# Closer stagger of the four batches through the middle stage of a two-layer transformer kernel

A Trainium2 kernel in raw Bass, reviewed for correctness before it was run.

## The reference

~~~python
import numpy as np
import jax
import jax.numpy as jnp
def _softmax(x, axis=-1):
    return jax.nn.softmax(x, axis=axis)
def _gelu(x):
    return jax.nn.gelu(x, approximate=True)
def _silu(x):
    return jax.nn.silu(x)
def _sigmoid(x):
    return jax.nn.sigmoid(x)
def _layernorm(x, axis=-1, eps=1e-05):
    m = jnp.mean(x, axis=axis, keepdims=True)
    v = jnp.var(x, axis=axis, keepdims=True)
    return (x - m) / jnp.sqrt(v + eps)
def _scatter_add(tgt, idx, src, axis=0):
    return tgt.at[idx].add(src)
def _segment_sum(src, seg, n):
    return jax.ops.segment_sum(src, seg, n)
kernel_name = 'mk_seq_postln_d2_jaxref_r8_32e182'
def setup_inputs(seed: int=0):
    np.random.seed(seed)
    _w = jnp.asarray
    def _L0_attn_setup():
        import jax, jax.numpy as jnp
        import numpy as np
        B, S, D, H = (2, 256, 128, 16)
        HD = D // H
        FF = 512
        NUM_ITERS = 8
        DT = 0.1
        LN_EPS = 1e-05
        def _ln(x, g, b):
            m = jnp.mean(x, axis=-1, keepdims=True)
            v = jnp.var(x, axis=-1, keepdims=True)
            return (x - m) * jax.lax.rsqrt(v + LN_EPS) * g + b
        def _forward(x, qkv_w, qkv_b, out_w, out_b, g_attn, b_attn, g1, b1, g2, b2, w_ctx, w_x, b_inl, ff_w1, ff_b1, ff_w2, ff_b2):
            b, s, d = x.shape
            xn = _ln(x, g_attn, b_attn)
            qkv = (xn @ qkv_w + qkv_b).reshape(b, s, 3, H, HD)
            qkv = jnp.transpose(qkv, (2, 0, 3, 1, 4))
            q, k, v = (qkv[0], qkv[1], qkv[2])
            scores = jnp.einsum('bhqd,bhkd->bhqk', q, k) / np.sqrt(HD).astype(np.float32)
            causal = jnp.triu(jnp.ones((s, s), dtype=bool), 1)
            scores = jnp.where(causal[None, None], -jnp.inf, scores)
            attn_w = jax.nn.softmax(scores, axis=-1)
            attn = jnp.einsum('bhqk,bhkd->bhqd', attn_w, v)
            attn = jnp.transpose(attn, (0, 2, 1, 3)).reshape(b, s, d)
            attn = attn @ out_w + out_b
            x = x + attn
            ctx = attn.reshape(b * s, d)
            xs = _ln(x, g1, b1).reshape(b * s, d)
            vs = jnp.zeros_like(xs)
            def step(carry, _):
                xs, vs = carry
                u = jnp.tanh(ctx @ w_ctx + xs @ w_x + b_inl)
                vn = vs + DT * (u - xs - vs)
                xn_ = xs + DT * vn
                return ((xn_, vn), None)
            (xs, vs), _ = jax.lax.scan(step, (xs, vs), None, length=NUM_ITERS)
            x = x + xs.reshape(b, s, d)
            h = _ln(x, g2, b2)
            h = jax.nn.gelu(h @ ff_w1 + ff_b1, approximate=False)
            x = x + (h @ ff_w2 + ff_b2)
            return x
        key = jax.random.key(seed)
        ks = jax.random.split(key, 16)
        def xav(k, shape):
            lim = np.sqrt(6.0 / (shape[0] + shape[1]))
            return jax.random.uniform(k, shape, minval=-lim, maxval=lim, dtype=jnp.float32)
        return {'x': jax.random.normal(ks[0], (B, S, D), dtype=jnp.float32), 'qkv_w': xav(ks[1], (D, 3 * D)), 'qkv_b': jnp.zeros((3 * D,), jnp.float32), 'out_w': xav(ks[2], (D, D)), 'out_b': jnp.zeros((D,), jnp.float32), 'g_attn': jnp.ones((D,), jnp.float32), 'b_attn': jnp.zeros((D,), jnp.float32), 'g1': jnp.ones((D,), jnp.float32), 'b1': jnp.zeros((D,), jnp.float32), 'g2': jnp.ones((D,), jnp.float32), 'b2': jnp.zeros((D,), jnp.float32), 'w_ctx': xav(ks[3], (D, D)), 'w_x': xav(ks[4], (D, D)), 'b_inl': jnp.zeros((D,), jnp.float32), 'ff_w1': xav(ks[5], (D, FF)), 'ff_b1': jnp.zeros((FF,), jnp.float32), 'ff_w2': xav(ks[6], (FF, D)), 'ff_b2': jnp.zeros((D,), jnp.float32)}
    _L0_attn_in = _L0_attn_setup()
    def _L0_ffn_setup():
        import jax, jax.numpy as jnp
        import numpy as np
        R = 64
        key = jax.random.key(seed)
        k1, k2, k3 = jax.random.split(key, 3)
        B, S, D_IN, D_OUT = (8, 512, 128, 128)
        x = jax.random.normal(k1, (B, S, D_IN), dtype=jnp.float32)
        weight = jax.random.normal(k2, (D_OUT, D_IN), dtype=jnp.float32) * (1.0 / np.sqrt(D_IN))
        disha = jax.random.normal(k3, (R, D_OUT), dtype=jnp.float32) * 0.01
        return {'x': x, 'weight': weight, 'disha': disha}
    _L0_ffn_in = _L0_ffn_setup()
    def _L1_attn_setup():
        import jax, jax.numpy as jnp
        import numpy as np
        B, S, E, H = (4, 256, 128, 16)
        HD = E // H
        key = jax.random.key(seed)
        ks = jax.random.split(key, 5)
        scale = 1.0 / np.sqrt(E)
        x = jax.random.normal(ks[0], (B, S, E), dtype=jnp.float32)
        Wqkv = jax.random.uniform(ks[1], (E, 3 * E), dtype=jnp.float32, minval=-scale, maxval=scale)
        bqkv = jax.random.uniform(ks[2], (3 * E,), dtype=jnp.float32, minval=-scale, maxval=scale)
        Wout = jax.random.uniform(ks[3], (E, E), dtype=jnp.float32, minval=-scale, maxval=scale)
        bout = jax.random.uniform(ks[4], (E,), dtype=jnp.float32, minval=-scale, maxval=scale)
        return {'x': x, 'Wqkv': Wqkv, 'bqkv': bqkv, 'Wout': Wout, 'bout': bout}
    _L1_attn_in = _L1_attn_setup()
    def _L1_ffn_setup():
        import jax, jax.numpy as jnp
        import numpy as np
        HIDDEN = 128
        INTER = 512
        key = jax.random.key(seed)
        k1, k2, k3, k4, k5 = jax.random.split(key, 5)
        hidden_states = jax.random.normal(k1, (4, 256, HIDDEN), dtype=jnp.float32)
        W1 = jax.random.normal(k2, (HIDDEN, INTER), dtype=jnp.float32) * (1.0 / np.sqrt(HIDDEN))
        b1 = jax.random.normal(k3, (INTER,), dtype=jnp.float32) * 0.02
        W2 = jax.random.normal(k4, (INTER, HIDDEN), dtype=jnp.float32) * (1.0 / np.sqrt(INTER))
        b2 = jax.random.normal(k5, (HIDDEN,), dtype=jnp.float32) * 0.02
        return {'hidden_states': hidden_states, 'W1': W1, 'b1': b1, 'W2': W2, 'b2': b2}
    _L1_ffn_in = _L1_ffn_setup()
    _d = {'L0_attn_x': _L0_attn_in['x'], 'L0_attn_qkv_w': _L0_attn_in['qkv_w'], 'L0_attn_qkv_b': _L0_attn_in['qkv_b'], 'L0_attn_out_w': _L0_attn_in['out_w'], 'L0_attn_out_b': _L0_attn_in['out_b'], 'L0_attn_g_attn': _L0_attn_in['g_attn'], 'L0_attn_b_attn': _L0_attn_in['b_attn'], 'L0_attn_g1': _L0_attn_in['g1'], 'L0_attn_b1': _L0_attn_in['b1'], 'L0_attn_g2': _L0_attn_in['g2'], 'L0_attn_b2': _L0_attn_in['b2'], 'L0_attn_w_ctx': _L0_attn_in['w_ctx'], 'L0_attn_w_x': _L0_attn_in['w_x'], 'L0_attn_b_inl': _L0_attn_in['b_inl'], 'L0_attn_ff_w1': _L0_attn_in['ff_w1'], 'L0_attn_ff_b1': _L0_attn_in['ff_b1'], 'L0_attn_ff_w2': _L0_attn_in['ff_w2'], 'L0_attn_ff_b2': _L0_attn_in['ff_b2'], 'L0_ffn_weight': _L0_ffn_in['weight'], 'L0_ffn_disha': _L0_ffn_in['disha'], 'L1_attn_Wqkv': _L1_attn_in['Wqkv'], 'L1_attn_bqkv': _L1_attn_in['bqkv'], 'L1_attn_Wout': _L1_attn_in['Wout'], 'L1_attn_bout': _L1_attn_in['bout'], 'L1_ffn_W1': _L1_ffn_in['W1'], 'L1_ffn_b1': _L1_ffn_in['b1'], 'L1_ffn_W2': _L1_ffn_in['W2'], 'L1_ffn_b2': _L1_ffn_in['b2']}
    _x0 = _d['L0_attn_x']
    _d['L0_attn_x'] = jax.random.normal(jax.random.fold_in(jax.random.key(seed), 1), (4, 1024, 128), dtype=_x0.dtype)
    del _x0
    return _d
def reference(L0_attn_x, L0_attn_qkv_w, L0_attn_qkv_b, L0_attn_out_w, L0_attn_out_b, L0_attn_g_attn, L0_attn_b_attn, L0_attn_g1, L0_attn_b1, L0_attn_g2, L0_attn_b2, L0_attn_w_ctx, L0_attn_w_x, L0_attn_b_inl, L0_attn_ff_w1, L0_attn_ff_b1, L0_attn_ff_w2, L0_attn_ff_b2, L0_ffn_weight, L0_ffn_disha, L1_attn_Wqkv, L1_attn_bqkv, L1_attn_Wout, L1_attn_bout, L1_ffn_W1, L1_ffn_b1, L1_ffn_W2, L1_ffn_b2):
    def _L0_attn_ref(x, qkv_w, qkv_b, out_w, out_b, g_attn, b_attn, g1, b1, g2, b2, w_ctx, w_x, b_inl, ff_w1, ff_b1, ff_w2, ff_b2):
        import jax, jax.numpy as jnp
        import numpy as np
        B, S, D, H = (2, 256, 128, 16)
        HD = D // H
        FF = 512
        NUM_ITERS = 8
        DT = 0.1
        LN_EPS = 1e-05
        def _ln(x, g, b):
            m = jnp.mean(x, axis=-1, keepdims=True)
            v = jnp.var(x, axis=-1, keepdims=True)
            return (x - m) * jax.lax.rsqrt(v + LN_EPS) * g + b
        def _forward(x, qkv_w, qkv_b, out_w, out_b, g_attn, b_attn, g1, b1, g2, b2, w_ctx, w_x, b_inl, ff_w1, ff_b1, ff_w2, ff_b2):
            b, s, d = x.shape
            xn = _ln(x, g_attn, b_attn)
            qkv = (xn @ qkv_w + qkv_b).reshape(b, s, 3, H, HD)
            qkv = jnp.transpose(qkv, (2, 0, 3, 1, 4))
            q, k, v = (qkv[0], qkv[1], qkv[2])
            scores = jnp.einsum('bhqd,bhkd->bhqk', q, k) / np.sqrt(HD).astype(np.float32)
            causal = jnp.triu(jnp.ones((s, s), dtype=bool), 1)
            scores = jnp.where(causal[None, None], -jnp.inf, scores)
            attn_w = jax.nn.softmax(scores, axis=-1)
            attn = jnp.einsum('bhqk,bhkd->bhqd', attn_w, v)
            attn = jnp.transpose(attn, (0, 2, 1, 3)).reshape(b, s, d)
            attn = attn @ out_w + out_b
            x = x + attn
            ctx = attn.reshape(b * s, d)
            xs = _ln(x, g1, b1).reshape(b * s, d)
            vs = jnp.zeros_like(xs)
            def step(carry, _):
                xs, vs = carry
                u = jnp.tanh(ctx @ w_ctx + xs @ w_x + b_inl)
                vn = vs + DT * (u - xs - vs)
                xn_ = xs + DT * vn
                return ((xn_, vn), None)
            (xs, vs), _ = jax.lax.scan(step, (xs, vs), None, length=NUM_ITERS)
            x = x + xs.reshape(b, s, d)
            h = _ln(x, g2, b2)
            h = jax.nn.gelu(h @ ff_w1 + ff_b1, approximate=False)
            x = x + (h @ ff_w2 + ff_b2)
            return x
        return _forward(x, qkv_w, qkv_b, out_w, out_b, g_attn, b_attn, g1, b1, g2, b2, w_ctx, w_x, b_inl, ff_w1, ff_b1, ff_w2, ff_b2)
    def _L0_ffn_ref(x, weight, disha):
        import jax, jax.numpy as jnp
        import numpy as np
        R = 64
        result = jnp.einsum('bsd,od->bso', x, weight)
        r = disha.shape[0]
        pooled = x.reshape(*x.shape[:-1], x.shape[-1] // r, r).sum(axis=-2)
        return result + pooled @ disha
    def _L1_attn_ref(x, Wqkv, bqkv, Wout, bout):
        import jax, jax.numpy as jnp
        import numpy as np
        B, S, E, H = (4, 256, 128, 16)
        HD = E // H
        b, s, e = x.shape
        qkv = x @ Wqkv + bqkv
        qkv = qkv.reshape(b, s, H, 3 * HD)
        q, k, v = (qkv[..., :HD], qkv[..., HD:2 * HD], qkv[..., 2 * HD:])
        scores = jnp.einsum('bqhd,bkhd->bhqk', q, k) / jnp.sqrt(jnp.float32(HD))
        attn = jax.nn.softmax(scores, axis=-1)
        out = jnp.einsum('bhqk,bkhd->bqhd', attn, v).reshape(b, s, e)
        return out @ Wout + bout
    def _L1_ffn_ref(hidden_states, W1, b1, W2, b2):
        import jax, jax.numpy as jnp
        import numpy as np
        HIDDEN = 128
        INTER = 512
        h = jax.nn.relu(jnp.einsum('bsh,hi->bsi', hidden_states, W1) + b1)
        return jnp.einsum('bsi,ih->bsh', h, W2) + b2
    x = L0_attn_x
    x = _layernorm(x + _L0_attn_ref(x, L0_attn_qkv_w, L0_attn_qkv_b, L0_attn_out_w, L0_attn_out_b, L0_attn_g_attn, L0_attn_b_attn, L0_attn_g1, L0_attn_b1, L0_attn_g2, L0_attn_b2, L0_attn_w_ctx, L0_attn_w_x, L0_attn_b_inl, L0_attn_ff_w1, L0_attn_ff_b1, L0_attn_ff_w2, L0_attn_ff_b2), axis=-1)
    x = _layernorm(x + _L0_ffn_ref(x, L0_ffn_weight, L0_ffn_disha), axis=-1)
    x = _layernorm(x + _L1_attn_ref(x, L1_attn_Wqkv, L1_attn_bqkv, L1_attn_Wout, L1_attn_bout), axis=-1)
    x = _layernorm(x + _L1_ffn_ref(x, L1_ffn_W1, L1_ffn_b1, L1_ffn_W2, L1_ffn_b2), axis=-1)
    return x
_drawn_inputs = setup_inputs
def setup_inputs(seed=0):
    import zlib
    import numpy as np
    out = dict(_drawn_inputs(seed))
    spreads = {'L0_attn_qkv_b': (0.0, 0.1),
     'L0_attn_out_b': (0.0, 0.1),
     'L0_attn_g_attn': (1.0, 0.6),
     'L0_attn_b_attn': (0.0, 0.1),
     'L0_attn_g1': (1.0, 0.2),
     'L0_attn_b1': (0.0, 0.271),
     'L0_attn_g2': (1.0, 0.2),
     'L0_attn_b2': (0.0, 0.416),
     'L0_attn_b_inl': (0.0, 0.8),
     'L0_attn_ff_b1': (0.0, 0.296),
     'L0_attn_ff_b2': (0.0, 0.268)}
    factors = {'L0_attn_w_ctx': 4.26, 'L1_ffn_b1': 4.999, 'L1_ffn_b2': 3.447}
    for name, (base, spread) in spreads.items():
        noise = np.random.default_rng([zlib.crc32(name.encode()), seed]).standard_normal(out[name].shape)
        drawn = base * np.exp(spread * noise) if base else spread * noise
        out[name] = jnp.asarray(drawn.astype(out[name].dtype))
    for name, factor in factors.items():
        out[name] = (out[name] * factor).astype(out[name].dtype)
    return out
~~~

## The kernel before

This version passed the check below.

Parts that the change does not touch are left out, as marked.

~~~python
import concourse.bass as bass
from concourse import mybir
from collections import namedtuple
from contextlib import ExitStack
F32 = mybir.dt.float32
BF16 = mybir.dt.bfloat16
ALU = mybir.AluOpType
ACT = mybir.ActivationFunctionType
AX_X = mybir.AxisListType.X
P = 128
B, SEQ, D = 4, 1024, 128
H, HD = 16, 8
FF = 512
ITERS = 8
DT = 0.1
EPS = 1e-5
TOK = B * SEQ
TILES = TOK // P
BANK = 512
CH = 512
CT = CH // P
QPART = (0, 0, 0, 1, 1, 2)
KPART = (0, 1, 2, 0, 1, 0)
NPROD = len(QPART)
PARTS = 3
MROW = NPROD * HD
ROWS = 64
GH = 4
PAIRS = GH // 2
NG = H // GH
QT = SEQ // P
QH = SEQ // CH
NGRP = B * NG
NPER = NGRP * QH
SCALE = 1.0 / float(HD) ** 0.5
# ... lines 36 to 44 left out
LOADS = 2 * 16 * (len(part_runs(QPART)) + len(part_runs(KPART)))
W_AT = {}
# ... lines 47 to 51 left out
W_COLS = _at
C_AT = {n: i for i, n in enumerate(
    ("bq0", "bk0", "bo0", "g_attn", "b_attn", "g1", "b1", "g2", "b2", "b_inl", "f0", "f1", "f2", "f3",
     "bq1", "bk1", "h0", "h1", "h2", "h3"))}
R_AT = {n: i for i, n in enumerate(("bv0", "fb2", "bv1", "bo1", "hb2"))}
# ... lines 57 to 72 left out
def stage_semaphores(nc, ctx, prefix):
    return lambda n: ctx.enter_context(nc.semaphore(f"{prefix}_{n}"))
# ... lines 75 to 131 left out
def attention(nc, ctx, all_units, place, scr, scr_m, slots, loaded, handed, v_tm, attn_tm, ident, mask2, id2, ident_bf,
              halved, pT, ps):
    PRING, MCOLS = 4, GH * CT
    u = all_units
    def sb(n, shape, dt):
        return ctx.enter_context(nc.sbuf_tensor(f"l_{n}", shape, dt))
# ... lines 138 to 393 left out
class Norms:
    STATS = {("first", "norm"): 0, ("mid", "turn_out"): 1, ("mid", "turn_xs"): 2, ("mid", ("down", 3)): 3,
             ("mid", "lin"): 4, ("last", "norm5"): 5, ("last", "norm6"): 6}
    SCALES = {("first", "scale"): 0, ("mid", "scale1"): 1, ("mid", "scale2"): 2, ("mid", "scale3"): 3,
# ... lines 398 to 408 left out
class RowNorm:
    def __init__(self, ctx, nc, norms, which):
        def sb(n, shape):
            return ctx.enter_context(nc.sbuf_tensor(f"n{which}_{n}", shape, F32))
# ... lines 413 to 476 left out
BETA = (1.0 - DT) ** 0.5
# ... lines 478 to 483 left out
FIRST_STEPS = ["norm", "scale", "turn", "q", "k", "v"]
# ... lines 485 to 568 left out
MID_STEPS = (["turn_attn", "out", "turn_out", "scale1", "turn1", "ctx"] + [("scan", k) for k in range(ITERS)]
# ... lines 570 to 712 left out
            dve.wait_ge(o_mm, b + 1)
            dve.wait_ge(xx_ready, b + 1)
            dve.tensor_tensor(x3[b], bank[b], xx[b], ALU.add).then_inc(x3_ready, 1)
            dve.wait_ge(x3_ready, b + 1)
            ln3.stats(dve, b, x3[b])
        elif name == "lin":
            dve.wait_ge(lin_mm, b + 1)
            ln4.stats(dve, b, bank[b])
        elif name in ("q", "k"):
            s = "qk".index(name)
            rest = (r1q, r1k)[s][b]
            dve.wait_ge(s_first[s], b + 1)
            dve.scalar_tensor_tensor(out=rest, in0=bank[b], scalar=C(f"b{name}1"), in1=parts[b][:, s, 0, :],
                                     op0=ALU.add, op1=ALU.subtract).then_inc(s_rest[s], 1)
            if name == "k":
                for s in range(2):
                    dve.wait_ge(s_second[s], b + 1)
                    dve.tensor_tensor(parts[b][:, s, 2, :], (r1q, r1k)[s][b], parts[b][:, s, 1, :], ALU.subtract)\
                        .then_inc(s_parted[s], 1)
        elif name == "v":
            dve.wait_ge(v_mm, b + 1)
            dve.wait_ge(s_parted[1], b + 1)
            dve.tensor_tensor(rows(r1k[b]), rows(bank[b]), R("bv1").unsqueeze(1).to_broadcast([P, QT, P]), ALU.add)\
                .then_inc(v_made, 1)
    def tensor(pe, name, b):
        if name == "turn_attn":
            pe.wait_ge(handed.normed, (b + 1) * NG * QH)
            if b == 0:
                pe.wait_ge(handed.w_in, 16)
            bank_free(pe, ("mid", b))
            turn_batch(pe, bank[b], attn[b], ident).then_inc(at_turned, 1)
        elif name == "out":
            pe.wait_ge(aT_ready, b + 1)
            batch_mm(pe, bank[b], W("o0"), aT[b]).then_inc(c_mm, 1)
        elif name == "turn_out":
            pe.wait_ge(cT_ready, b + 1)
            turn_batch(pe, bank[b], cT[b], ident).then_inc(c_turned, 1)
        elif name == "turn1":
            ln1.wait_scaled(pe, b)
            turn_batch(pe, bank[b], n_tm[b], ident).then_inc(n1_turned, 1)
        elif name == "ctx":
            pe.wait_ge(xs_ready, b + 1)
            batch_mm(pe, bank[b], W("ctx"), cT[b]).then_inc(ctx_mm, 1)
        elif name[0] == "scan":
            k = name[1]
            if k == 0:
                if b == 0:
                    pe.wait_ge(handed.wx_ready, ITERS - 1)
                pe.wait_ge(cx_ready, b + 1)
            else:
                pe.wait_ge(refilled[b % 2], (ITERS - 1) * (b // 2) + k)
                pe.wait_ge(moved[b % 2], ITERS * (b // 2) + k)
            batch_mm(pe, bank[b], wx_of[k], ring[b][k % 2], start=False).then_inc(z_ready[b % 2], 1)
        elif name == "turn_xs":
            pe.wait_ge(moved[b % 2], ITERS * (b // 2 + 1))
            turn_batch(pe, bank[b], ring[b][0], ident).then_inc(xs_turned, 1)
        elif name == "turn2":
            ln2.wait_scaled(pe, b)
            turn_batch(pe, bank[b], n_tm[b], ident).then_inc(n2_turned, 1)
        elif name[0] == "up":
            j = name[1]
            if j == 0:
                pe.wait_ge(hT_ready, b + 1)
            else:
                pe.wait_ge(gelued, 4 * b + j)
            batch_mm(pe, bank[b], W("f1")[:, j * P:(j + 1) * P], hT[b]).then_inc(f_mm, 1)
        elif name[0] == "down":
            pe.wait_ge(gelued, 4 * b + 4)
            for t in (2 * name[1], 2 * name[1] + 1):
                for j in range(4):
                    last = pe.matmul(bank[b][:, t * P:(t + 1) * P], hh[b][j][:, t * P:(t + 1) * P],
                                     W("f2")[:, j * P:(j + 1) * P], start=j == 0, stop=j == 3)
            if name[1] == 3:
                last.then_inc(o_mm, 1)
        elif name == "turn3":
            ln3.wait_scaled(pe, b)
            turn_batch(pe, bank[b], y1[b], ident).then_inc(y1_turned, 1)
        elif name == "lin":
            if b == 0:
                pe.wait_ge(handed.lin_ready, 1)
            pe.wait_ge(y1T_ready, b + 1)
            batch_tokens_out(pe, bank[b], yT[b], w_lin).then_inc(lin_mm, 1)
        elif name == "turn4":
            ln4.wait_scaled(pe, b)
            turn_batch(pe, bank[b], xs_tm[b], ident).then_inc(y2_turned, 1)
        elif name in ("q", "k"):
            s = "qk".index(name)
            if s == 0:
                pe.wait_ge(y2T_ready, b + 1)
            else:
                pe.wait_ge(s_rest[0], b + 1)
            batch_mm(pe, bank[b], W(f"{name}1"), yT[b]).then_inc(s_mm[s], 1)
        elif name == "v":
            pe.wait_ge(s_rest[1], b + 1)
            batch_tokens_out(pe, bank[b], yT[b], W("v1")).then_inc(v_mm, 1)
    return Stage(sync, gpsimd, scalar, vector, tensor), ln4, y2_turned
LAST_STEPS = (["turn_attn", "out", "norm5", "scale5", "turn5"] + [("up", j) for j in range(4)]
              + [("down", i) for i in range(4)] + ["norm6", "scale6"])
def last_stage(nc, ctx, W, C, R, out, work, bank, bank_free, handed, steps_before, ln4, y2_turned, x_tm, attn_tm, ident,
               norms):
    sem = stage_semaphores(nc, ctx, "e")
    aT = [work[b][:, 0, :] for b in range(B)]
    y3 = [work[b][:, 1, :] for b in range(B)]
    hT = y4 = [work[b][:, 2, :] for b in range(B)]
    attn = [batch_of(attn_tm, b) for b in range(B)]
    xb = x1 = yb = x4 = [batch_of(x_tm, b) for b in range(B)]
    hh = [[aT[b], y3[b], work[b][:, 3, :], attn[b]] for b in range(B)]
    ln5, ln6 = (RowNorm(ctx, nc, norms, i) for i in (5, 6))
    at_turned, aT_ready, o_mm, xb_ready, x1_ready, yb_ready, y3_turned, hT_ready, d_mm = (
        sem(n) for n in "at_turned aT_ready o_mm xb_ready x1_ready yb_ready y3_turned hT_ready d_mm".split())
    f_mm, relued = ([sem(f"{n}{j}") for j in range(4)] for n in ("f_mm", "relued"))
    stored = sem("stored")
    def sync(sp, name, b):
        if name == "scale6":
            ln6.wait_scaled(sp, b)
            sp.dma_start(out[b, :, :].rearrange("(n p) d -> p n d", p=P), rows(y4[b])).then_inc(stored, 16)
            if b == B - 1:
                sp.wait_ge(stored, 16 * B)
    def gpsimd(pool, name, b):
        if name == "turn_attn":
            ln4.wait_scaled(pool, b)
            pool.wait_ge(y2_turned, b + 1)
            pool.tensor_tensor(rows(xb[b]), rows(xb[b]), R("bo1").unsqueeze(1).to_broadcast([P, QT, P]), ALU.add)\
                .then_inc(xb_ready, 1)
        elif name == "scale5":
            ln5.root(pool, b)
            ln5.wait_scaled(pool, b)
            pool.tensor_tensor(rows(yb[b]), rows(y3[b]), R("hb2").unsqueeze(1).to_broadcast([P, QT, P]), ALU.add)\
                .then_inc(yb_ready, 1)
        elif name == "scale6":
            ln6.root(pool, b)
    def scalar(act, name, b):
        if name == "turn_attn":
            act.wait_ge(handed.written[1][b], 32)
            act.wait_ge(handed.v_mm[1], b + 1)
            if b in SHARED:
                act.wait_ge(handed.weighed, steps_before)
            act.wait_ge(at_turned, b + 1)
            act.activation(aT[b], bank[b], ACT.Copy).then_inc(aT_ready, 1)
        elif name == "scale5":
            ln5.scale(act, b, x1[b], y3[b])
        elif name == "scale6":
            ln6.scale(act, b, x4[b], y4[b])
        elif name == "turn5":
            act.wait_ge(y3_turned, b + 1)
            act.activation(hT[b], bank[b], ACT.Copy).then_inc(hT_ready, 1)
        elif name[0] == "up":
            j = name[1]
            act.wait_ge(f_mm[j], b + 1)
            if j == 1:
                act.wait_ge(yb_ready, b + 1)
            act.activation(hh[b][j], bank[b], ACT.Relu, bias=C(f"h{j}")).then_inc(relued[j], 1)
    def vector(dve, name, b):
        if name == "norm5":
            dve.wait_ge(o_mm, b + 1)
            dve.wait_ge(xb_ready, b + 1)
            dve.tensor_tensor(x1[b], bank[b], xb[b], ALU.add).then_inc(x1_ready, 1)
            dve.wait_ge(x1_ready, b + 1)
            ln5.stats(dve, b, x1[b])
        elif name == "scale5":
            ln5.scale_rest(dve, b, x1[b], y3[b])
        elif name == "scale6":
            ln6.scale_rest(dve, b, x4[b], y4[b])
        elif name == "norm6":
            dve.wait_ge(d_mm, b + 1)
            dve.wait_ge(yb_ready, b + 1)
            dve.tensor_tensor(x4[b], bank[b], yb[b], ALU.add).then_inc(handed.out_made, 1)
            dve.wait_ge(handed.out_made, b + 1)
            ln6.stats(dve, b, x4[b])
    def tensor(pe, name, b):
        if name == "turn_attn":
            pe.wait_ge(handed.normed, NPER + (b + 1) * NG * QH)
            bank_free(pe, ("last", b))
            turn_batch(pe, bank[b], attn[b], ident).then_inc(at_turned, 1)
        elif name == "out":
            pe.wait_ge(aT_ready, b + 1)
            batch_tokens_out(pe, bank[b], aT[b], W("o1")).then_inc(o_mm, 1)
        elif name == "turn5":
            ln5.wait_scaled(pe, b)
            turn_batch(pe, bank[b], y3[b], ident).then_inc(y3_turned, 1)
        elif name[0] == "up":
            j = name[1]
            if j == 0:
                pe.wait_ge(hT_ready, b + 1)
            else:
                pe.wait_ge(relued[j - 1], b + 1)
            batch_mm(pe, bank[b], W("g1")[:, j * P:(j + 1) * P], hT[b]).then_inc(f_mm[j], 1)
        elif name[0] == "down":
            pe.wait_ge(relued[3], b + 1)
            for t in (2 * name[1], 2 * name[1] + 1):
                for j in range(4):
                    last = pe.matmul(bank[b][:, t * P:(t + 1) * P], hh[b][j][:, t * P:(t + 1) * P],
                                     W("g2")[:, j * P:(j + 1) * P], start=j == 0, stop=j == 3)
            if name[1] == 3:
                last.then_inc(d_mm, 1)
    return Stage(sync, gpsimd, scalar, vector, tensor)
SHARED = (1, 2)
RING = 3
LEAD = 24
PACE = 3
MID_AT = (0, 8, 13, 18)
LAST_AT = (0, 8, 10, 12)
class Program:
    def __init__(self, units):
        out = [(b + i, 0, -b, ("first", name, b)) for i, name in enumerate(FIRST_STEPS) for b in range(B)]
        at = len(FIRST_STEPS) + B
        out += [(len(FIRST_STEPS) - 1, 1, 0, ("load", 0)), (at - 0.9, 1, 0, ("load", 1)), (at - 0.8, 1, 0, ("load", 2))]
        attn = [units.order(layer) for layer in range(2)]
        at -= attn[0][0][0]
        out += [(at + tick, 1, n, entry) for n, (tick, entry) in enumerate(attn[0])]
        end = at + units.end[0]
        def batches(stage, steps, offsets, end):
            for b, off in enumerate(offsets):
                for i, name in enumerate(steps):
                    s = off + i
                    t = end - LEAD + PACE * s if PACE * s < LEAD else end + 10 + s
                    out.append((t, 2, b, (stage, name, b)))
            return end + 10
        mid = batches("mid", MID_STEPS, MID_AT, end)
        free = mid + MID_AT[0] + len(MID_STEPS)
        done = mid + MID_AT[-1] + len(MID_STEPS)
        out += [(free - 0.5, 1, n, ("load", NGRP + n)) for n in range(NG - 1)]
        first_key = done + 1.5
        out += [(first_key + (tick if tick > 0 else tick / 2), 1, n, entry) for n, (tick, entry) in enumerate(attn[1])]
        end = first_key + units.end[1] - units.end[0]
        batches("last", LAST_STEPS, LAST_AT, end)
        self.order = [x[-1] for x in sorted(out, key=lambda x: x[:3])]
        self.slot, self.before = {}, {}
        held, had, at = {}, [None] * (RING + 1), 0
        ends = {"first": FIRST_STEPS[-1], "mid": MID_STEPS[-1], "last": LAST_STEPS[-1]}
        for entry in self.order:
            if entry[0] in ends:
                stage, name, b = entry
                if b not in held:
                    held[b] = stage
                    self.before[stage, b] = had[b]
                if name == ends[stage]:
                    had[b] = (held.pop(b), b)
            elif entry[0] in ("turn_max", "turn_out") and RING not in held:
                self.slot[entry], self.before[entry] = RING, had[RING]
                had[RING] = entry
            elif entry[0] in ("key", "max", "turn_max", "turn_out"):
                at = next(s for s in ((at + n) % RING for n in range(1, RING + 1)) if s not in held)
                self.slot[entry], self.before[entry] = at, had[at]
                had[at] = entry
Handed = namedtuple("Handed", "keyed exped weighed normed out_made wx_ready lin_ready ones_set w_in written v_mm v_made parted")
def two_layer_kernel(nc, x, w_pack, c_pack, r_pack, out):
    scr = [nc.dram_tensor(f"scr_{n}", [PARTS * HD, H, TOK], BF16, kind="Internal").ap() for n in ("q0", "k0", "q1", "k1")]
    scr_m = [nc.dram_tensor(f"scr_m{i}", [NPER, 3 * GH * CT, P], BF16, kind="Internal").ap() for i in range(2)]
    with ExitStack() as ctx:
        def sb(n, shape, dt=F32):
            return ctx.enter_context(nc.sbuf_tensor(n, shape, dt))
        def sem(n):
            return ctx.enter_context(nc.semaphore(n))
        def words(t):
            return t.rearrange("p h t -> p (h t)").bitcast(F32)
        x_tm = sb("x_tm", [P, TILES, D])
        v_tm = sb("v_tm", [P, TILES, D])
        attn_tm = sb("attn_tm", [P, TILES, D])
        w_sb = sb("w_sb", [P, W_COLS])
        c_sb = sb("c_sb", [P, len(C_AT)])
        r_sb = sb("r_sb", [P, len(R_AT), D])
        slots = [[sb(f"{side}s{u}", [P, PAIRS, SEQ], BF16) for u in range(NG)] for side in "QK"]
        wx = sb("wx", [P, ITERS - 1, D])
        w_lin = sb("w_lin", [P, D])
        ident = sb("ident", [P, P])
        ident_bf = sb("ident_bf", [P, P], BF16)
        mask_neg = sb("mask_neg", [P, P], BF16)
        mask2, id2 = sb("mask2", [P, 2, P], BF16), sb("id2", [P, 2, P], BF16)
        consts = [sb(n, [P, QT]) for n in ("eps", "neg_half", "zero")]
        def W(n):
            at, width = W_AT[n]
            return w_sb[:, at:at + width]
        def C(n):
            return c_sb[:, C_AT[n]:C_AT[n] + 1]
        def R(n):
            return r_sb[:, R_AT[n], :]
        own = sb("own", [P, 2, 4, SEQ])
        shared = sb("shared", [P, 2, 4, SEQ])
        work = [own[:, 0], shared[:, 0], shared[:, 1], own[:, 1]]
        pT = [shared[:, i // 2, 2 * (i % 2):2 * (i % 2) + 2, :].rearrange("p a (h c) -> p (a h) c", c=CH)
              for i in range(GH)]
        ps = ctx.enter_context(nc.psum_tensor("ps", [P, 8 * BANK], F32))
        bank = [ps[:, 2 * b * BANK:2 * (b + 1) * BANK] for b in range(B)]
        w_first_in, w_in, small_in, blank, cut_out, id_ready, halved, consts_set, lin_added = (sem(n) for n in (
            "w_first_in w_in small_in blank cut_out id_ready halved consts_set lin_added").split())
        x_in = [sem(f"x_in{b}") for b in range(B)]
        loaded = [[sem(f"loaded{layer}_{u}") for u in range(NG)] for layer in range(2)]
        handed = Handed(*(sem(n) for n in "keyed exped weighed normed out_made wx_ready lin_ready ones_set".split()), w_in,
                        [[sem(f"written{layer}_{b}") for b in range(B)] for layer in range(2)],
                        [sem(f"v_mm{layer}") for layer in range(2)], [sem(f"v_made{layer}") for layer in range(2)],
                        [[sem(f"{s}_parted{layer}") for s in "qk"] for layer in range(2)])
        W_FIRST = 3 * D
        units = Units()
        program = Program(units)
        norms = Norms(ctx, nc, consts, program.order)
        wx_of = [W("x")] + [wx[:, k, :] for k in range(ITERS - 1)]
        first = first_stage(nc, ctx, W, C, R, scr[0:2], work, bank, handed, x_in, x_tm, v_tm, attn_tm, ident[:, :], norms,
                            small_in, w_first_in)
        attn, clear_values, clear_maxima, bank_free, evacuated, v_copied = attention(
            nc, ctx, units, program, (scr[0:2], scr[2:4]), scr_m, slots, loaded, handed, v_tm, attn_tm, ident[:, :],
            mask2, id2, ident_bf[:, :], halved, pT, ps)
        def free_for(of):
            def free(pe, what):
                if what[1] == RING:
                    pe.wait_ge(evacuated, of * NPER)
                else:
                    bank_free(pe, what)
            return free
        mid, ln4, y2_turned = middle_stage(
            nc, ctx, W, C, R, scr[2:4], work, bank, free_for(1), handed, v_copied, units.steps_end[0], x_tm, v_tm,
            attn_tm, ident[:, :], norms, wx_of, w_lin[:, :])
        last = last_stage(nc, ctx, W, C, R, out, work, bank, free_for(2), handed, units.steps_end[1], ln4, y2_turned, x_tm,
                          attn_tm, ident[:, :], norms)
        stages = {"first": first, "mid": mid, "last": last}
        with nc.Block() as block:
            @block.sync
            def _(sp):
                for b in range(B):
                    sp.dma_start(x_tm[:, b * QT:(b + 1) * QT, :],
                                 x[b, :, :].rearrange("(n p) d -> p n d", p=P)).then_inc(x_in[b], 16)
                sp.dma_start(w_sb[:, W_FIRST:], w_pack[:, W_FIRST:]).then_inc(w_in, 16)
                sp.wait_ge(cut_out, 2)
                sp.wait_ge(id_ready, 1)
                for par in range(2):
                    for j in range(2):
                        for to, of in ((mask2, mask_neg), (id2, ident_bf)):
                            sp.dma_start(to[ROWS * par:ROWS * (par + 1), j, :], of[ROWS * j:ROWS * (j + 1), :])\
                                .then_inc(halved, 16)
                for entry in program.order:
                    if entry[0] in stages:
                        stages[entry[0]].sync(sp, *entry[1:])
                    else:
                        attn.sync(sp, entry)
            @block.scalar
            def _(act):
                act.dma_start(w_sb[:, 0:W_FIRST], w_pack[:, 0:W_FIRST]).then_inc(w_first_in, 16)
                act.dma_start(c_sb[:, :], c_pack).then_inc(small_in, 16)
                act.dma_start(r_sb[:, :, :], r_pack.unsqueeze(0).to_broadcast([P, len(R_AT), D]))\
                    .then_inc(small_in, 16)
                for entry in program.order:
                    if entry[0] in stages:
                        stages[entry[0]].scalar(act, *entry[1:])
                    else:
                        attn.scalar(act, entry)
            @block.gpsimd
            def _(pool):
                pool.memset(ident[:, :], 0.0).then_inc(blank, 1)
                pool.memset(mask_neg[:, :], 0.0).then_inc(blank, 1)
                for t, value in zip(consts, (EPS, -0.5, 0.0)):
                    pool.memset(t[:, :], value).then_inc(consts_set, 1)
                pool.wait_ge(blank, 2)
                pool.affine_select(out=ident[:, :], in_=ident[:, :], compare_op=ALU.not_equal, fill=1.0, base=0,
                                   pattern=[[-1, P]], channel_multiplier=1).then_inc(cut_out, 1)
                pool.affine_select(out=mask_neg[:, :], in_=mask_neg[:, :], compare_op=ALU.is_ge, fill=-3.0e38, base=0,
                                   pattern=[[-1, P]], channel_multiplier=1).then_inc(cut_out, 1)
                clear_values(pool)
                pool.wait_ge(consts_set, 3)
                for entry in program.order:
                    if entry == ("load", 0):
                        pool.wait_ge(w_in, 16)
                        for k in range(1, ITERS):
                            pool.tensor_scalar(wx[:, k - 1, :], W("x"), BETA ** k, None, ALU.mult)\
                                .then_inc(handed.wx_ready, 1)
                        pool.tensor_tensor(w_lin[:, :], W("lin"), W("dis"), ALU.add).then_inc(lin_added, 1)
                        pool.wait_ge(lin_added, 1)
                        pool.tensor_tensor(w_lin[:, :], w_lin[:, :], ident[:, :], ALU.add).then_inc(handed.lin_ready, 1)
                    if entry[0] in stages:
                        stages[entry[0]].gpsimd(pool, *entry[1:])
                    else:
                        attn.gpsimd(pool, entry)
            @block.vector
            def _(dve):
                for u in range(NG):
                    dve.memset(words(slots[1][u][:, :, :]), BF16_ONES).then_inc(handed.ones_set, 1)
                dve.wait_ge(cut_out, 1)
                dve.tensor_copy(ident_bf[:, :], ident[:, :]).then_inc(id_ready, 1)
                clear_maxima(dve)
                for entry in program.order:
                    if entry[0] in stages:
                        stages[entry[0]].vector(dve, *entry[1:])
                    else:
                        attn.vector(dve, entry)
            @block.tensor
            def _(pe):
                pe.wait_ge(cut_out, 2)
                pe.wait_ge(id_ready, 1)
                for entry in program.order:
                    if entry[0] in stages:
                        stages[entry[0]].tensor(pe, *entry[1:])
                    else:
                        attn.tensor(pe, entry)
def kernel(**inputs):
    import numpy as np
    import concourse.bacc as bacc
    from concourse import mybir as mb
    from concourse.bass_utils import run_bass_kernel_spmd
    a = {n: np.asarray(v) for n, v in inputs.items()}
    def by_dim(w):
        return w.reshape(w.shape[:-1] + (H, HD)).swapaxes(-1, -2).reshape(w.shape)
    def parts0(w):
# ... lines 1114 to 1135 left out
    for name, v in (("x", a["L0_attn_x"]), ("w_pack", w_pack), ("c_pack", c_pack), ("r_pack", r_pack)):
        v = np.ascontiguousarray(v)
        arrays[f"in_{name}"] = v
        args.append(nc.dram_tensor(f"in_{name}", v.shape, mb.dt.from_np(v.dtype), kind="ExternalInput").ap())
    args.append(nc.dram_tensor("out_0", (B, SEQ, D), mb.dt.float32, kind="ExternalOutput").ap())
# ... lines 1141 to 1144 left out
~~~

## The change

The kernel pipelines four batches through the middle stage, which covers the layer-0 output projection, the scan, the FFN, the linear layer and the layer-1 projections. Each batch is offset from the one before by a fixed number of steps. The new offsets start every batch five steps after its predecessor, where the second batch used to wait eight. This should fill idle engine time at the start of the stage and bring the layer-1 attention forward by three steps.

~~~diff
--- before.py
+++ after.py
@@ -909,9 +909,9 @@
 SHARED = (1, 2)
 RING = 3
 LEAD = 24
 PACE = 3
-MID_AT = (0, 8, 13, 18)
+MID_AT = (0, 5, 10, 15)
 LAST_AT = (0, 8, 10, 12)
 class Program:
     def __init__(self, units):
         out = [(b + i, 0, -b, ("first", name, b)) for i, name in enumerate(FIRST_STEPS) for b in range(B)]
~~~

## The check

The check is the build for the chip, then a run in the instruction-level simulator with its race detector on. The run must end, and the outputs must be finite and agree with the reference within bounds. The ways it can end:

A. it passes
B. a data race: two accesses to the same memory (SBUF, PSUM or DRAM) that nothing orders, a PSUM bank conflict among them
C. a semaphore race: a wait that different increments can meet, or an increment or clear that is not ordered with a wait and can change what the wait sees
D. deadlock or hang: instructions wait on each other for ever, whether the build finds the cycle, the simulator stops, or the run times out
E. NaN or inf turns up in an output or on the way
F. wrong values: finite, but they differ from the reference by more than the check allows
G. a read of memory that was never written or still holds another tile's data, or an access out of bounds
H. the build refuses the kernel: no space, an operand or instruction that the hardware rules do not allow, or a check of the builder such as low-precision accumulation
I. the chip stops the program with an error

## The review, before the run

`MID_AT` feeds only `Program`, which sorts every entry into one order that all five engines follow. The positions in each engine's stream change. The question is whether some wait now stands ahead of the work that satisfies it.

**Where the entries move.** `batches` uses `t = end - LEAD + PACE * s if PACE * s < LEAD else end + 10 + s`, with LEAD 24 and PACE 3. Steps s = 0..7 land inside the tail of layer-0 attention, at end-24 to end-3. From s = 8 they land at end+18 or later.
- Before: batch 1 began at s = 8. Since 24 < 24 is false, its first step was at end+18, after attention. Only batch 0 ran inside attention.
- After: batch 1 begins at s = 5. `turn_attn` is at end-9, `out` at end-6 and `turn_out` at end-3. Batches 2 and 3, at s = 10 and 15, still start after attention.

**The doubtful place: batch 1's `turn_attn` and `out`.** `work = [own[:, 0], shared[:, 0], shared[:, 1], own[:, 1]]`, and `pT` is cut from `shared`. Batches 1 and 2 therefore reuse the memory holding attention's exponentials, hence `SHARED = (1, 2)`. The last stage guards this with `if b in SHARED: act.wait_ge(handed.weighed, steps_before)` before it writes `aT`. The middle stage's scalar code is not shown, but `middle_stage` receives `units.steps_end[0]` where `last_stage` receives `units.steps_end[1]`. The same guard is almost certainly there: all layer-0 weighing steps must finish before batch 1's `aT` is written.

At end-9 that guard looks unsatisfiable:
1. ACT reaches batch 1's `turn_attn` and waits for `weighed` to reach the layer-0 total.
2. About nine ticks of attention entries still follow in ACT's stream. Their exponentials are what the remaining weighing matmuls need.
3. PE reaches `("mid", "out", 1)` at end-6 and waits on `pe.wait_ge(aT_ready, b + 1)`, that is 2. The last weighing matmuls come after it in PE's own stream.

ACT waits for PE's last weighings. PE waits for ACT's `aT`, and each holds the needed work behind its own wait. The Trainium skill's big-picture page says each engine runs its own instruction stream and synchronizes only through semaphores, so nothing steps around a blocked wait. Step 3 closes the cycle even if another engine writes `aT`. If the guard were missing, the result would be a race on `pT` instead.

This reading assumes `units.end[0]` marks the end of the layer-0 steps. The `+ 10` slack after `end` and the reuse of `units.end[1] - units.end[0]` support that. `LAST_AT` also starts batch 1 at 8 = LEAD / PACE.

**Checked and found safe**
- Bank slots: from end-9 banks 0 and 1 are held, so the `next(s for s in ...)` search still finds slot 2. Slot 3 stays free for `turn_out`.
- Batch 1's input: `normed` must reach 2·4·2 = 16 of 32, which fits groups finishing batch by batch.
- Parity semaphores `refilled`, `moved` and `z_ready`: scans start at step index 6. They occupy s = 6..13, 11..18, 16..23 and 21..28, so batches 0 and 2 do not overlap, nor do 1 and 3.
- `moved` at `turn_xs`: batch 0 needs 8 at s = 14, before batch 2's first scan at 16.
- `gelued`, waited as `4 * b + j`: a spacing of 5 exceeds the four `up` steps, so batches keep their order.
- Counters waited as `b + 1`: every step name still runs in increasing b.
- `free` and `done` are derived from the offsets, and batches 1 to 3 keep their spacing of five, so the layer-1 overlap is unchanged.
- Shapes, dtypes, arithmetic and memory allocation are untouched.

Least trust: `MID_AT[1] = 5` against the `weighed` guard.

A 6%, B 4%, C 2%, D 84%, E 0.5%, F 1%, G 1%, H 1%, I 0.5%.

Forecast: D.

## The result

The version deadlocked.

~~~text
DeadlockException: Deadlock detected!
simulate(): machine quiescent with 52 timeline(s) still parked — deadlock:
  core 0 I-13935: parked on DeviceAcquire { device: Engine { engine: PE, component: WAIT_STAGE }, role: OTHER, parts: DeviceParts { mask: 65535, mode: 0 } }
  core 0 I-13935: parked on SemWait { wait: SyncWait { sync_type: semaphore, id: 122, ant_name: Some("exped"), wait_mode: sem_ge_imm, wait_value: Some(313), wait_reg: None }, receive_overhead_ns: 29 }
  core 0 I-13936: parked on DeviceAcquire { device: Engine { engine: PE, component: WAIT_STAGE }, role: OTHER, parts: DeviceParts { mask: 65535, mode: 0 } }
  core 0 I-13938: parked on DeviceAcquire { device: Engine { engine: PE, component: WAIT_STAGE }, role: OTHER, parts: DeviceParts { mask: 65535, mode: 0 } }
  core 0 I-13939: parked on DeviceAcquire { device: Engine { engine: PE, component: WAIT_STAGE }, role: OTHER, parts: DeviceParts { mask: 65535, mode: 0 } }
  core 0 I-13940: parked on DeviceAcquire { device: Engine { engine: PE, component: WAIT_STAGE }, role: OTHER, parts: DeviceParts { mask: 65535, mode: 0 } }
  core 0 I-13941: parked on DeviceAcquire { device: Engine { engine: PE, component: WAIT_STAGE }, role: OTHER, parts: DeviceParts { mask: 65535, mode: 0 } }
  core 0 I-13943: parked on DeviceAcquire { device: Engine { engine: PE, component: WAIT_STAGE }, role: OTHER, parts: DeviceParts { mask: 65535, mode: 0 } }
  core 0 I-13944: parked on DeviceAcquire { device: Engine { engine: PE, component: WAIT_STAGE }, role: OTHER, parts: DeviceParts { mask: 65535, mode: 0 } }
  core 0 I-13947: parked on DeviceAcquire { device: Engine { engine: PE, component: ISSUE_QUEUE }, role: OTHER, parts: DeviceParts { mask: 65535, mode: 0 } }
  core 0 I-2118: parked on SemWait { wait: SyncWait { sync_type: semaphore, id: 123, ant_name: Some("weighed"), wait_mode: sem_ge_imm, wait_value: Some(192), wait_reg: None }, receive_overhead_ns: 4 }
  core 0 I-485: parked on SemWait { wait: SyncWait { sync_type: semaphore, id: 143, ant_name: Some("q_parted1"), wait_mode: sem_ge_imm, wait_value: Some(1), wait_reg: None }, receive_overhead_ns: 0 }
  core 0 I-4998: parked on SemWait { wait: SyncWait { sync_type: semaphore, id: 122, ant_name: Some("exped"), wait_mode: sem_ge_imm, wait_value: Some(316), wait_reg: None }, receive_overhead_ns: 35 }
  core 0 I-5000: parked on DeviceAcquire { device: Engine { engine: Pool, component: WAIT_STAGE }, role: OTHER, parts: DeviceParts { mask: 65535, mode: 0 } }
  core 0 I-5002: parked on DeviceAcquire {
~~~

## The repair

A later version passed the same check. Against the failing version:

~~~diff
--- before.py
+++ after.py
@@ -904,19 +904,19 @@
                     last = pe.matmul(bank[b][:, t * P:(t + 1) * P], hh[b][j][:, t * P:(t + 1) * P],
                                      W("g2")[:, j * P:(j + 1) * P], start=j == 0, stop=j == 3)
             if name[1] == 3:
                 last.then_inc(d_mm, 1)
     return Stage(sync, gpsimd, scalar, vector, tensor)
 SHARED = (1, 2)
 RING = 3
 LEAD = 24
 PACE = 3
-MID_AT = (0, 5, 10, 15)
+MID_AT = (0, 8, 12, 16)
 LAST_AT = (0, 8, 10, 12)
 class Program:
     def __init__(self, units):
         out = [(b + i, 0, -b, ("first", name, b)) for i, name in enumerate(FIRST_STEPS) for b in range(B)]
         at = len(FIRST_STEPS) + B
         out += [(len(FIRST_STEPS) - 1, 1, 0, ("load", 0)), (at - 0.9, 1, 0, ("load", 1)), (at - 0.8, 1, 0, ("load", 2))]
         attn = [units.order(layer) for layer in range(2)]
         at -= attn[0][0][0]
         out += [(at + tick, 1, n, entry) for n, (tick, entry) in enumerate(attn[0])]
~~~

## Why

**The lines.** `MID_AT` went from `(0, 8, 13, 18)` to `(0, 5, 10, 15)`, and `batches` places each step with `t = end - LEAD + PACE * s if PACE * s < LEAD else end + 10 + s`. With LEAD 24 and PACE 3, s = 8 gives 24 < 24, which is false, so the step lands at end+18. At offset 8 batch 1 therefore starts after layer-0 attention. At offset 5 its first three steps have s = 5, 6, 7 and land at end-9, end-6 and end-3, inside attention.

Batch 1 is in `SHARED`. Its work area `shared[:, 0]` is also part of `pT`. Its use must wait until layer 0 has finished weighing, and the last stage shows that form: `act.wait_ge(handed.weighed, steps_before)`. The middle stage's own line is left out above, but the tool shows a wait on `weighed` for 192. That number fits a causal layer total: 16 groups, each with 4 key tiles for the first query half and 8 for the second, 16 · 12 = 192. This count is an inference.

**The order of events.** Every engine follows one `program.order`.
1. In that order `("mid", "turn_attn", 1)` at end-9 comes first. The layer-0 attention entries after end-9 follow it.
2. The waiter on `weighed` >= 192 (I-2118) is read here as batch 1's guard, which stands at or soon after that first place. Only weighing in the later entries can bring the count to 192.
3. PE is parked at I-13935 on `exped` >= 313. It waits for exponentials that have not been made.
4. On this reading those exponentials come later in the stream of the engine that waits for 192.

So that engine waits for PE's weighing, and PE waits for that engine's exponentials. The other waits fit as consequences: `exped` >= 316 at I-4998, and `q_parted1` >= 1, which concerns layer 1's query parts.

**The repair.** `MID_AT = (0, 8, 12, 16)` returns batch 1 to 8, so all its steps again come after attention, and the guard is reached when the remaining weighing is already ahead of it. That cures the cycle; no wait was weakened, so `pT` stays protected. The 12 and 16 have no part in this deadlock: batches 2 and 3 were already past the threshold at 10 and 15. They set the spacing behind batch 1 and keep some of the wanted gain over 13 and 18. A version that changes only the 5 to an 8 was not run.

**Not settled.** No printed line gives the engine of I-2118 or of the `exped` increments. ACT is the reading that fits the last stage's code. How 313 divides into attention steps cannot be counted from the lines shown. The tool's list is also cut off.

## On a chip

It would very likely hang on a chip too (not run), because the cycle lies in each engine's instruction order and its semaphore waits, and not in a rule of the checker. The Trainium skill's page on debugging hangs names an unsatisfiable set of semaphore waits as a cause of kernel hangs, and there the execute would end in a timeout.

## The review in hindsight

The review was right, and the deciding step was to evaluate the threshold: "After: batch 1 begins at s = 5. `turn_attn` is at end-9", set against the `SHARED` guard on `weighed`. It inferred the hidden middle-stage guard from the last stage's line and from `units.steps_end[0]`, and the tool's `weighed` wait for 192 fits that.

One real flaw is where it stopped PE. It wrote "PE reaches `("mid", "out", 1)` at end-6 and waits on `pe.wait_ge(aT_ready, b + 1)`". The tool shows PE on `exped` >= 313 instead. The review's own point 2 had already closed the cycle: the exponentials needed by the weighing matmuls stand behind the guard. Step 3 was not needed, and "Step 3 closes the cycle even if another engine writes `aT`" describes a wait PE had not reached in this run.

The slot search in `Program` did find a slot for every entry, since the program was built and run. The findings on parity semaphores and later counters were not settled by this run, which stopped early.

## What to carry to other kernels

When a schedule constant moves entries in an order that several engines share, work out each moved entry's new position and list the waits it carries. A wait for the full total of a counter must stand after all the entries that feed that counter, in every engine that the feeding chain passes through. Look for thresholds in the placement formula: here offset 8 was exactly LEAD / PACE, and a smaller one put the wait for a finished phase inside that phase.
